# A change to a kernel

A Trainium2 kernel in Tile. Each change is traced through the code before it is run; then its result is given, and at the end why.

## The kernel

This version passes the check below. Parts that the changes do not touch are left out, as marked.

~~~python
import math
from contextlib import ExitStack
import numpy as np
import concourse.bass as bass
import concourse.tile as tile
from concourse import mybir
from concourse.masks import make_identity
F32 = mybir.dt.float32
I32 = mybir.dt.int32
U32 = mybir.dt.uint32
AF = mybir.ActivationFunctionType
ALU = mybir.AluOpType
AX = mybir.AxisListType
PSUM = bass.MemoryType.PSUM
DRAM = bass.MemoryType.DRAM
B = 16
S = 112
D = 256
T = B * S
SK = 375
CK = 125
NCH = SK // CK
G4 = 4
NG = B // G4
GC = G4 * S
NEG = -1.0e30
ALL_OFFSETS = list(range(41)) + [128, 96, 384]
OFFS = list(range(40, -1, -1)) + [96]
OFF_ROWS = [ALL_OFFSETS.index(o) for o in OFFS]
NOFF = len(OFFS)
PAD = 96
SKW = 152
class Kern:
    def __init__(self, ctx, tc, ins):
        self.tc, self.nc, self.ins = tc, tc.nc, ins
        nc = self.nc
        self.const = ctx.enter_context(tc.tile_pool(name="const", bufs=1))
        self.ps_pool = ctx.enter_context(tc.tile_pool(name="ps", bufs=8, space=PSUM))
        self.w_pool = ctx.enter_context(tc.tile_pool(name="w", bufs=6))
        self.bc_pool = ctx.enter_context(tc.tile_pool(name="bc", bufs=4))
        self.res_pool = ctx.enter_context(tc.tile_pool(name="res", bufs=1))
        self.dram = ctx.enter_context(tc.tile_pool(name="dram", bufs=1, space=DRAM))
# ... lines 43 to 56 left out
    def bank(self, name):
        return self.ps_pool.tile([128, 512], F32, tag="bank", name=name)
    def weight(self, name, k, n, src=None):
        t = self.w_pool.tile([128, 2048], F32, tag="w", name=f"w_{name}")
        v = t[:, : k * n].rearrange("p (k n) -> p k n", k=k)
        self.nc.sync.dma_start(out=v, in_=self.ins[name] if src is None else src)
        return v
    def brow(self, name, n=D):
        t = self.bc_pool.tile([128, 512], F32, tag="bc", name=f"bc_{name}")
# ... lines 66 to 70 left out
    def col(self, name):
        a, n = COL_AT[name]
        return self.cols_sb[:, a : a + n]
    def shp(self, name):
        a, n = SHAPE_AT[name]
        return self.shape_sb[:, a : a + n]
    def ev(self, out, in_):
        self.n_ev += 1
        if self.n_ev % 2:
            self.nc.vector.tensor_copy(out, in_)
        else:
            self.nc.scalar.copy(out, in_)
    def ev_affine(self, out, in_, scale, bias):
# ... lines 84 to 86 left out
        else:
            self.nc.scalar.activation(out, in_, AF.Identity, bias=bias, scale=scale)
    def transpose(self, out, in_):
        k = in_.shape[0]
        self.nc.tensor.transpose(out, in_, self.ident[:k, :k])
    def mm(self, out, pairs):
        n = len(pairs)
        for i, (l, r) in enumerate(pairs):
            self.nc.tensor.matmul(out, lhsT=l, rhs=r, start=i == 0, stop=i == n - 1)
    def rstd(self, wk, var, eps, name):
        p, n = var.shape
# ... lines 98 to 102 left out
    def stats(self, wk, srcs, name):
        n, p = len(srcs), srcs[0].shape[0]
        st = wk.tile([128, 8, 6], F32, tag="bn_st", bufs=3, name=f"st_{name}")
        mv = wk.tile([128, 8, 2], F32, tag="bn_mv", bufs=3, name=f"mv_{name}")
        for i, s in enumerate(srcs):
            self.nc.vector.bn_stats(st[:p, i, :], s)
            self.nc.vector.bn_aggr(mv[:p, i, :], st[:p, i, :])
        return mv[:p, :n, :]
    def layer_norm(self, wk, src, name, xT=None, nat=None, g=None, b=None, store=None, bufs=2):
        for q in range(NG):
            self.ln_group(
                wk, src, q, name, None if xT is None else xT[:, :, q * GC : (q + 1) * GC],
                None if nat is None else nat[:, q * G4 : (q + 1) * G4, :], g, b, store, bufs,
            )
    def ln_group(self, wk, src, q, name, xT=None, nat=None, g=None, b=None, store=None, bufs=2):
        nc = self.nc
        bs = range(q * G4, (q + 1) * G4)
        mv = self.stats(wk, [src[:, i, :] for i in bs], f"{name}{q}")
        rs = self.rstd(wk, mv[:, :, 1], 1e-5, f"{name}{q}")
        xn = nat
        if nat is None:
            xn = wk.tile([S, G4, D], F32, tag="ln_xn", bufs=bufs, name=f"xn_{name}{q}")
        for j, i in enumerate(bs):
            nc.vector.tensor_scalar(xn[:, j, :], src[:, i, :], mv[:, j, 0:1], rs[:, j : j + 1], ALU.subtract, ALU.mult)
        if store is not None:
            store(q, xn)
        if xT is None:
            return
        for kk in range(2):
            ps = self.bank(f"lnT_{name}{q}{kk}")
            for j in range(G4):
                self.transpose(ps[:, j * S : (j + 1) * S], xn[:, j, kk * 128 : (kk + 1) * 128])
            if g is None:
                self.ev(xT[:, kk, :], ps[:, :GC])
            else:
# ... lines 138 to 149 stand in the diff
    shape[axis] = n
# ... lines 151 to 262 stand in the diff
    sq = wk.tile([128, 16, 64], F32, tag="l2_sq", bufs=1, name=f"sq_{name}")
    for n in range(2):
        nc.scalar.activation(sq[:p, n * 8 : n * 8 + 8, :], banks[n][:p, :].rearrange("p (h d) -> p h d", h=8), AF.Square)
    ss = wk.tile([128, 16], F32, tag="l2_ss", bufs=3, name=f"ss_{name}")
    nc.vector.tensor_reduce(ss[:p], sq[:p], AX.X, ALU.add)
    nm = wk.tile([128, 16], F32, tag="l2_nm", bufs=3, name=f"nm_{name}")
    nc.gpsimd.tensor_tensor(nm[:p], ss[:p], K.phalf[:p], ALU.pow)
    nc.vector.tensor_scalar(nm[:p], nm[:p], 1e-12, None, ALU.max)
    nc.vector.reciprocal(nm[:p], nm[:p])
    for n in range(2):
        nc.vector.tensor_tensor(
            out[:, n * 8 : n * 8 + 8, :],
            banks[n][:p, :].rearrange("p (h d) -> p h d", h=8),
            bcast(nm[:p, n * 8 : n * 8 + 8], 2, 64),
            ALU.mult,
        )
def l0_xattn(K):
    nc, tc = K.nc, K.tc
    wq, wkk, wv = (K.weight(f"L0x_{n}", 2, 1024) for n in ("wq", "wk", "wv"))
    wo = K.weight("L0x_wo", 8, D)
    w1 = K.weight("L0x_w1", 2, 1024)
    w2 = K.weight("L0x_w2", 8, D)
    g1, b1, g2, b2 = (K.col(f"L0x_{n}") for n in ("ln1_g", "ln1_b", "ln2_g", "ln2_b"))
    bo_bc, bm_bc = K.brow("L0x_bo"), K.brow("L0x_b2")
    with tc.tile_pool(name="l0x", bufs=1) as w_all:
        Q = w_all.tile([S, B, D], F32, name="Q")
        x1 = w_all.tile([S, B, D], F32, name="x1")
        with tc.tile_pool(name="l0x_a", bufs=2) as wk:
            qnT = wk.tile([128, 2, T], F32, bufs=1, name="qnT")
# ... lines 292 to 294 left out
            K.layer_norm(wk, K.x, "l0xa", nat=Q)
            K.layer_norm(wk, Q, "l0xb", xT=qnT, g=g1, b=b1)
            for b in range(B):
                nc.gpsimd.tensor_tensor(x1[:, b, :], Q[:, b, :], bo_bc[:S, :], ALU.add)
            for b in range(B):
                cx = wk.tile([CK, NCH, D], F32, tag="cx", bufs=3, name=f"cx{b}")
                nc.sync.dma_start(out=cx, in_=K.ins["ctx"][b].rearrange("(c p) d -> p c d", p=CK))
                mv = K.stats(wk, [cx[:, c, :] for c in range(NCH)], f"cx{b}")
                rs = K.rstd(wk, mv[:, :, 1], 1e-5, f"cx{b}")
                for c in range(NCH):
                    nc.vector.tensor_scalar(cx[:, c, :], cx[:, c, :], mv[:, c, 0:1], rs[:, c : c + 1], ALU.subtract, ALU.mult)
# ... lines 306 to 311 left out
                kn, vn = [], []
# ... lines 313 to 319 left out
                    v = wk.tile([CK, 1024], F32, tag="vn", bufs=4, name=f"vn{b}{c}")
# ... lines 321 to 341 left out
                qT = wk.tile([128, 8, S], F32, tag="qT", name=f"qT{b}")
                oT = wk.tile([128, 8, S], F32, tag="oT", name=f"oT{b}")
# ... lines 344 to 356 left out
        with tc.tile_pool(name="l0x_m", bufs=2) as wk:
# ... lines 358 to 372 left out
def top2(K, wk, vals, name):
# ... lines 374 to 380 left out
    pr = wk.tile([S, 2], F32, tag="t2_pr", name=f"pr_{name}")
# ... lines 382 to 388 left out
def l0_ffn(K):
    nc, tc = K.nc, K.tc
    V = nc.vector
# ... lines 392 to 399 left out
    with tc.tile_pool(name="l0f", bufs=2) as wk, tc.tile_pool(name="l0f1", bufs=1) as w1:
        cst = w1.tile([128, K.ins["l0f_cols"].shape[1]], F32, name="cst")
        nc.sync.dma_start(out=cst, in_=K.ins["l0f_cols"])
        def shp(name):
            lo, n = L0F_AT[name]
            return cst[:, lo : lo + n]
# ... lines 406 to 424 left out
        for h in range(NH):
            X = wk.tile([128, M4, 32], F32, tag="X", bufs=1, name=f"X{h}")
            OH = wk.tile([64, 4, M4, 2], F32, tag="OH", bufs=1, name=f"OH{h}")
            P = wk.tile([128, M4, 2], F32, tag="P", bufs=1, name=f"P{h}")
            for g in range(2):
                q = 2 * h + g
                xT = wk.tile([128, 2, GC], F32, tag="xT", name=f"xT{q}")
# ... lines 432 to 434 left out
                for r in range(4):
                    eng = nc.sync if r % 2 else nc.scalar
# ... lines 437 to 442 left out
                idx, pr = top2(K, wk, lgs, f"u{q}")
# ... lines 444 to 496 left out
            for r in range(2):
                idx, pr = top2(K, wk, lgs[:, r, :], f"d{h}{r}")
# ... lines 499 to 540 left out
def l1_attn(K):
# ... lines 542 to 545 left out
    with tc.tile_pool(name="l1a", bufs=2) as wk, tc.tile_pool(name="l1a1", bufs=1) as w1:
# ... lines 547 to 549 left out
        xT = w1.tile([128, 2, T], F32, name="xT")
        h = w1.tile([128, B, S], F32, name="h")
        K.layer_norm(wk, K.x, "l1a", xT=xT)
        for q in range(NG):
# ... lines 554 to 564 left out
            hq = h[:, q * G4 : (q + 1) * G4, :].rearrange("p b s -> p (b s)")
            nc.vector.scalar_tensor_tensor(hq, ps[:, :GC], K.col("L1a_Bb"), s2, ALU.add, ALU.mult)
        k = 1
        while k < S:
            for q in range(NG):
                hq = h[:, q * G4 : (q + 1) * G4, :]
# ... lines 571 to 596 left out
    K.nc.sync.dma_start(out=t, in_=K.ins["ctxT"][:, :, b * SK : (b + 1) * SK])
# ... lines 598 to 600 left out
    K.nc.sync.dma_start(out=mi, in_=K.ins["mask"][b])
# ... lines 602 to 604 left out
def softmax_rows(K, wk, banks, scale, neg, name):
# ... lines 606 to 608 left out
    mx = wk.tile([S, n], F32, tag="sm_mx", bufs=3, name=f"mx_{name}")
    sm = wk.tile([S, n], F32, tag="sm_sm", bufs=3, name=f"sm_{name}")
    for i, ps in enumerate(banks):
        if neg is None:
            nc.vector.tensor_reduce(mx[:, i : i + 1], ps[:S, :SK], AX.X, ALU.max)
        else:
            nc.vector.tensor_tensor_reduce(
                out=e[:, i, :], in0=ps[:S, :SK], in1=neg, scale=1.0, scalar=-3.0e38,
                op0=ALU.add, op1=ALU.max, accum_out=mx[:, i : i + 1],
            )
    nc.vector.tensor_scalar(mx, mx, -scale, None, ALU.mult)
    for i, ps in enumerate(banks):
        src = ps[:S, :SK] if neg is None else e[:, i, :]
        nc.scalar.activation(e[:, i, :], src, AF.Exp, bias=mx[:, i : i + 1], scale=scale, accum_out=sm[:, i : i + 1])
    nc.vector.reciprocal(sm, sm)
    return e, sm
HROW = 16
def head16(ap):
    return ap.rearrange("p (h d) -> p h d", h=16)
def head_block(t, g):
    return t[:, 4 * g : 4 * g + 4, :].rearrange("p h d -> p (h d)")
def padded_tiles(K, pool, shape, name, behind=None):
    ts = [pool.tile(shape + [16, 32], F32, tag=f"{name}{i}", name=f"{name}{i}") for i in range(2)]
    for t in ts:
        K.nc.gpsimd.memset(t, 0.0)
        if behind is not None:
            at = (slice(None),) * (len(shape) + 1) + (slice(HROW, HROW + 1),)
            K.nc.gpsimd.memset(t[at], behind)
    return ts
def add_output_bias(K, wk, wo, bv, bo, name):
    bb = wk.tile([128, 2, S], F32, tag="bv_b", bufs=1, name=f"bvb_{name}")
    K.nc.vector.tensor_copy(bb, bcast(bv, 2, S))
    ps = K.bank(f"bo_{name}")
    K.mm(ps[:S, :D], [(bb[:, kk, :], wo[:, kk, :]) for kk in range(2)])
    K.nc.vector.tensor_tensor(bo[:S], bo[:S], ps[:S, :D], ALU.add)
    for b in range(B):
        K.nc.gpsimd.tensor_tensor(K.x[:, b, :], K.x[:, b, :], bo[:S], ALU.add)
def score_banks(K, qT, kT, g, name):
    banks = [K.bank(f"ha_s{name}{g}{j}") for j in range(4)]
    for j in range(4):
        at = slice(32 * j, 32 * j + 32)
        K.nc.tensor.matmul(banks[j][:S, :SK], lhsT=qT[at, g, :], rhs=kT[at, g, :], start=True, stop=True)
    return banks
def head_values(K, po, vp, eT, c, g):
    for j in range(4):
        K.nc.tensor.matmul(
            po[32 * j : 32 * j + 32, g * S : (g + 1) * S], lhsT=vp[:, c, 4 * g + j, :], rhs=eT[:, j, :],
            start=c == 0 and g == 0, stop=c == NCH - 1 and g == 3,
        )
def heads_finish(K, wk, po, wo, into, name):
    nc = K.nc
    oT = wk.tile([128, 4, S], F32, tag="hf_oT", name=f"hoT_{name}")
    nc.scalar.copy(oT.rearrange("p g s -> p (g s)"), po[:, :GC])
    ps = K.bank(f"hf_n{name}")
    for g in range(4):
        K.transpose(ps[:S, g * 128 : (g + 1) * 128], oT[:, g, :])
    pv = ps[:S, :].rearrange("p (h d) -> p h d", h=16)
    rs = wk.tile([S, 16], F32, tag="hf_rs", name=f"hrs_{name}")
    nc.vector.reciprocal(rs, pv[:, :, HROW])
    on = wk.tile([S, D], F32, tag="hf_on", name=f"hon_{name}")
    nc.vector.tensor_tensor(head16(on), pv[:, :, :16], bcast(rs, 2, 16), ALU.mult)
    ps = K.bank(f"hf_t{name}")
    for kk in range(2):
        K.transpose(ps[:, kk * S : (kk + 1) * S], on[:, kk * 128 : (kk + 1) * 128])
    o2 = wk.tile([128, 2, S], F32, tag="hf_o2", name=f"ho2_{name}")
    nc.scalar.copy(o2.rearrange("p k s -> p (k s)"), ps[:, : 2 * S])
    ps = K.bank(f"hf_w{name}")
    K.mm(ps[:S, :D], [(o2[:, kk, :], wo[:, kk, :]) for kk in range(2)])
    nc.vector.tensor_tensor(into, into, ps[:S, :D], ALU.add)
def zip_steps(*gens):
    last = [None] * len(gens)
    live = list(range(len(gens)))
    while live:
        for i in list(live):
            try:
                last[i] = next(gens[i])
            except StopIteration:
                live.remove(i)
    return last
def l1_xattn(K):
    nc, tc = K.nc, K.tc
    wq, wkk, wv = (K.weight(f"L1x_{n}", 2, D) for n in ("wq", "wk", "wv"))
    with tc.tile_pool(name="l1x", bufs=2) as wk:
        xT = wk.tile([128, 2, T], F32, bufs=1, name="xT")
        K.layer_norm(wk, K.x, "l1x", xT=xT)
        for q in range(NG):
            qT = wk.tile([128, 2, GC], F32, tag="qT", name=f"qT{q}")
            for m in range(2):
                ps = K.bank(f"l1x_q{q}{m}")
                K.mm(ps[:, :GC], [(wq[:, kk, m * 128 : (m + 1) * 128], xT[:, kk, q * GC : (q + 1) * GC]) for kk in range(2)])
                K.ev(qT[:, m, :], ps[:, :GC])
            for i in range(G4):
# ... lines 701 to 703 left out
                kT = wk.tile([128, 2, SK], F32, tag="kT", name=f"kT{b}")
                v = wk.tile([CK, NCH, D], F32, tag="v", name=f"v{b}")
                for m in range(2):
                    ps = K.bank(f"l1x_k{b}{m}")
                    K.mm(ps[:, :SK], [(wkk[:, kk, m * 128 : (m + 1) * 128], cT[:, kk, :]) for kk in range(2)])
                    K.ev(kT[:, m, :], ps[:, :SK])
                for c in range(NCH):
                    ps = K.bank(f"l1x_v{b}{c}")
                    K.mm(ps[:CK, :D], [(cT[:, kk, c * CK : (c + 1) * CK], wv[:, kk, :]) for kk in range(2)])
                    K.ev(v[:, c, :], ps[:CK, :D])
                ps = K.bank(f"l1x_s{b}")
                K.mm(ps[:S, :SK], [(qT[:, kk, i * S : (i + 1) * S], kT[:, kk, :]) for kk in range(2)])
# ... lines 716 to 720 left out
                K.ev(eT, ps[:CK, : NCH * S].rearrange("p (c s) -> p c s", c=NCH))
# ... lines 722 to 724 left out
class Sorted:
    def __init__(self, K, pool, E, name):
        self.K, self.E, self.name = K, E, name
        self.NT = (2 * T + E * 127) // 128
        self.xd = K.dram.tile([T, D], F32, name=f"{name}_xd")
        self.ys = K.dram.tile([self.NT * 128, D], F32, name=f"{name}_ys")
        self.shapes = pool.tile([128, K.ins["sort_cols"].shape[1]], F32, name=f"{name}_shapes")
        K.nc.sync.dma_start(out=self.shapes, in_=K.ins["sort_cols"])
    def shp(self, name):
        a, n = SORT_AT[name]
        return self.shapes[:, a : a + n]
    def store_rows(self, q, xn):
        self.K.nc.sync.dma_start(out=self.xd[q * GC : (q + 1) * GC, :].rearrange("(b s) d -> s b d", b=G4), in_=xn)
    def place(self, pool, tmp, i8, pr):
        K, E, NT, nm = self.K, self.E, self.NT, self.name
        V = K.nc.vector
        self.pr = pr
# ... lines 742 to 762 left out
        st = tmp.tile([128, E, 14], F32, name=f"{nm}_st")
        V.tensor_tensor(st, bcast(cu[:, B, :], 2, 14), bcast(self.shp("steps"), 1, E), ALU.is_gt)
# ... lines 765 to 775 left out
        V.tensor_tensor(te, bcast(en, 1, NT), bcast(self.shp("tiles")[:, :NT], 2, E), ALU.is_le)
# ... lines 777 to 790 left out
        V.tensor_tensor(up, bcast(sm[:, 0, :], 2, 13), bcast(self.shp("steps")[:S, 1:], 1, 2 * B), ALU.is_ge)
# ... lines 792 to 797 left out
        V.tensor_tensor(ot, bcast(sm[:, 1, :], 2, NT), bcast(self.shp("tiles")[:S, :NT], 1, 2 * B), ALU.is_equal)
        V.tensor_tensor(ot, ot, bcast(self.shp("token")[:S, :], 2, NT), ALU.mult)
        op = tmp.tile([S, 2 * B, 128], F32, name=f"{nm}_op")
        V.tensor_tensor(op, bcast(sm[:, 3, :], 2, 128), bcast(self.shp("rows")[:S, :], 1, 2 * B), ALU.is_equal)
        ps = K.bank(f"{nm}_list")
# ... lines 803 to 811 left out
        K, nm = self.K, self.name
# ... lines 813 to 816 left out
        ps = K.bank(f"{nm}_xT{t}")
        for kk in range(2):
            K.transpose(ps[:, kk * 128 : (kk + 1) * 128], xr[:, kk * 128 : (kk + 1) * 128])
        xT = wk.tile([128, 2, 128], F32, tag="so_xT", bufs=3, name=f"{nm}_xT{t}")
        K.ev(xT.rearrange("p k s -> p (k s)"), ps[:, :256])
        return xT
    def store(self, wk, t, ps, bias=None):
# ... lines 824 to 828 left out
        self.K.nc.sync.dma_start(out=self.ys[t * 128 : (t + 1) * 128, :], in_=y)
    def add(self, wk):
        K = self.K
# ... lines 832 to 860 left out
def l1_ffn(K):
    nc, tc = K.nc, K.tc
    wg = K.weight("L1f_wg", 2, 17)
    with tc.tile_pool(name="l1f", bufs=2) as wk, tc.tile_pool(name="l1f1", bufs=1) as w1:
        so = Sorted(K, w1, 16, "l1f")
        xT = w1.tile([128, 2, T], F32, name="xT")
        K.layer_norm(wk, K.x, "l1f", xT=xT, store=so.store_rows)
        ps = K.bank("l1f_lg")
# ... lines 869 to 872 left out
        mx = w1.tile([S, B], F32, name="mx")
# ... lines 874 to 882 left out
        i8, pr = top2_weights(K, w1, gt, True, "l1f")
# ... lines 884 to 914 left out
def l2_attn(K):
# ... lines 916 to 919 left out
    with tc.tile_pool(name="l2a", bufs=2) as wk, tc.tile_pool(name="l2a1", bufs=1) as w1:
# ... lines 921 to 924 left out
        for i in range(2):
            lefts.append(w1.tile([64, GC], F32, tag=f"left{i}", name=f"left{i}"))
            nc.gpsimd.memset(lefts[i], 0.0)
            nc.gpsimd.memset(lefts[i][:8, :], 1.0)
            rights.append(w1.tile([64, G4, 8, S], F32, tag=f"right{i}", name=f"right{i}"))
# ... lines 930 to 932 left out
            frs.append(w1.tile([S, 8, 64], F32, tag=f"fr{i}", name=f"fr{i}"))
# ... lines 934 to 936 left out
        xT = w1.tile([128, 2, T], F32, name="xT")
# ... lines 938 to 952 left out
            mx = wk.tile([8, G4], F32, tag="mx", name=f"mx{q}")
# ... lines 954 to 977 left out
            oT = wk.tile([128, 4, S], F32, tag="oT", name=f"oT{b}")
# ... lines 979 to 986 left out
            on = wk.tile([S, D], F32, tag="on", name=f"on{b}")
# ... lines 988 to 1006 left out
        ahead = None
# ... lines 1008 to 1020 left out
def l2_xattn(K):
# ... lines 1022 to 1024 left out
    wo = K.weight("L2x_wo", 2, D)
    with tc.tile_pool(name="l2x", bufs=2) as wk, tc.tile_pool(name="l2x1", bufs=1) as w1:
        vps = padded_tiles(K, w1, [CK, NCH], "vp", behind=1.0)
        kps = padded_tiles(K, w1, [CK, NCH], "kp")
        qps = padded_tiles(K, w1, [S], "qp")
        xT = w1.tile([128, 2, T], F32, name="xT")
        K.layer_norm(wk, K.x, "l2x", xT=xT, bufs=1)
        add_output_bias(K, wk, wo, K.col("L2x_vb"), K.brow("L2x_bo"), "l2x")
        for kk in range(2):
# ... lines 1034 to 1036 left out
        def project(b):
            cT = load_context(K, wk, b)
            kv = wk.tile([CK, NCH, 2, D], F32, tag="kv", name=f"kv{b}")
            kp, vp, qp = kps[b % 2], vps[b % 2], qps[b % 2]
            for c in range(NCH):
                ps = K.bank(f"l2x_kv{b}{c}")
                K.mm(ps[:CK, :], [(cT[:, kk, c * CK : (c + 1) * CK], wkv[:, kk, :]) for kk in range(2)])
                nc.vector.tensor_tensor(kv[:, c].rearrange("p f d -> p (f d)"), ps[:CK, :], bkv[:CK], ALU.add)
            yield
            ps = K.bank(f"l2x_q{b}")
            K.mm(ps[:S, :D], [(xT[:, kk, b * S : (b + 1) * S], wq[:, kk, :]) for kk in range(2)])
            qn = wk.tile([S, D], F32, tag="qn", name=f"qn{b}")
            nc.vector.tensor_tensor(qn, ps[:S, :D], bq[:S], ALU.add)
            mq = K.stats(wk, [qn], f"l2x_q{b}")
            rq = K.rstd(wk, mq[:, :, 1], 1e-6, f"l2x_q{b}")
            mv = K.stats(wk, [kv[:, c, f, :] for c in range(NCH) for f in range(2)], f"l2x_kv{b}")
            rs = K.rstd(wk, mv[:, :, 1], 1e-6, f"l2x_kv{b}")
            nc.vector.tensor_scalar(qp[:, :, :16], head16(qn), mq[:, 0, 0:1], rq[:, 0:1], ALU.subtract, ALU.mult)
            for c in range(NCH):
                for f, (t, eng) in enumerate(((kp, nc.vector), (vp, nc.gpsimd))):
                    i = 2 * c + f
                    eng.tensor_scalar(t[:, c, :, :16], head16(kv[:, c, f, :]), mv[:, i, 0:1], rs[:, i : i + 1], ALU.subtract, ALU.mult)
            yield
            ps = K.bank(f"l2x_qT{b}")
            qT = wk.tile([128, 4, S], F32, tag="qT", name=f"qT{b}")
            for g in range(4):
                K.transpose(ps[:, g * S : (g + 1) * S], head_block(qp, g))
            for g in range(4):
                nc.scalar.activation(qT[:, g, :], ps[:, g * S : (g + 1) * S], AF.Identity, bias=qb[:, g : g + 1], scale=qs[:, g : g + 1])
            kT = wk.tile([128, 4, SK], F32, tag="kT", name=f"kT{b}")
            for g in range(4):
                ps = K.bank(f"l2x_kT{b}{g}")
                for c in range(NCH):
                    K.transpose(ps[:, c * CK : (c + 1) * CK], head_block(kp[:, c], g))
                nc.scalar.activation(kT[:, g, :], ps[:, :SK], AF.Identity, bias=kb[:, g : g + 1], scale=ks[:, g : g + 1])
                if g % 2:
                    yield
            yield qT, kT, vp, load_mask(K, wk, b)
# ... lines 1075 to 1080 left out
                mx = wk.tile([S, 2, 4], F32, tag="mx", bufs=3, name=f"mx{b}{g}")
# ... lines 1082 to 1111 left out
def l2_ffn(K):
    nc, tc = K.nc, K.tc
    wr = K.weight("L2f_wr", 2, 8)
    with tc.tile_pool(name="l2f", bufs=2) as wk, tc.tile_pool(name="l2f1", bufs=1) as w1:
# ... lines 1116 to 1119 left out
        with tc.tile_pool(name="l2f_r", bufs=1) as wr1:
            xT = wr1.tile([128, 2, T], F32, name="xT")
# ... lines 1122 to 1158 left out
def l3_generate(K, pool, wg):
    nc = K.nc
    K.l3w, K.l3b = {}, {}
# ... lines 1162 to 1169 left out
        K.l3w[n] = pool.tile([128, k, m], F32, tag=f"l3w_{n}", name=f"l3w_{n}")
    K.l3b["col"] = pool.tile([128, 12], F32, tag="l3b_col", name="l3b_col")
    for n in ("ca", "cp", "cm"):
        K.l3b[n] = pool.tile([128, D], F32, tag=f"l3b_{n}", name=f"l3b_{n}")
    cc = K.col("L3a_bcol").rearrange("p (f n) -> p f n", f=4)
    tmp = wg.tile([128, 12], F32, tag="tmpc", name="l3tmpc")
    for lo, hi, n in ((0, 4, "ca"), (4, 12, "cf")):
        combine(K.l3b["col"][:, lo:hi], [cc[:, i, lo:hi] for i in range(4)], K.col(f"L3a_{n}_Wl_b"), tmp[:, lo:hi])
    for n in ("ca", "cp", "cm"):
        yield
        st = wg.tile([128, 4, 512], F32, tag="st", name=f"str_{n}")
# ... lines 1181 to 1184 left out
    for n, k, m in L3A_W:
        flat = K.l3w[n].rearrange("p k n -> p (k n)")
        for lo in range(0, k * m, 512):
            yield
            st = wg.tile([128, 4, 512], F32, tag="st", name=f"st_{n}{lo}")
# ... lines 1190 to 1192 left out
def l3_attn(K):
    nc, tc = K.nc, K.tc
    ws, bias = K.l3w, K.l3b
    with tc.tile_pool(name="l3a", bufs=2) as wk, tc.tile_pool(name="l3a1", bufs=1) as w1:
# ... lines 1197 to 1200 left out
        vps = [w1.tile([S, 16, 32], F32, tag=f"vp{i}", name=f"vp{i}") for i in range(2)]
# ... lines 1202 to 1208 left out
            nc.vector.tensor_scalar(qb[:, p, :], bias["col"][:, 0:2], par[:, p : p + 1], None, ALU.mult)
        hT, qz, kT = {}, {}, {}
        def project(q):
            at = slice(q * G4, (q + 1) * G4)
            K.ln_group(wk, K.x, q, "l3aa", nat=hs[:, at, :])
            yield
            hT[q] = wk.tile([128, 2, GC], F32, tag="hT", name=f"hT{q}")
            K.ln_group(wk, hs, q, "l3ab", xT=hT[q], g=K.col("L3a_ln1_g"), b=K.col("L3a_ln1_b"))
            for b in range(q * G4, (q + 1) * G4):
                nc.gpsimd.tensor_tensor(hs[:, b, :], hs[:, b, :], bias["cp"][:S], ALU.add)
            yield
            qz[q] = wk.tile([128, 2, 2, GC], F32, tag="qz", name=f"qz{q}")
            kT[q] = wk.tile([128, 2, GC], F32, tag="kT", name=f"kT{q}")
            for m in range(4):
                ps = K.bank(f"l3a_qk{q}{m}")
                K.mm(ps[:, :GC], [(ws["ca"][:, kk, m * 128 : (m + 1) * 128], hT[q][:, kk, :]) for kk in range(2)])
                if m < 2:
                    nc.vector.tensor_scalar(qz[q][:, 0, m, :], ps[:, :GC], par[:, 0:1], qb[:, 0, m : m + 1], ALU.mult, ALU.add)
                    nc.scalar.activation(qz[q][:, 1, m, :], ps[:, :GC], AF.Identity, bias=qb[:, 1, m : m + 1], scale=par[:, 1:2])
                else:
                    nc.scalar.activation(kT[q][:, m - 2, :], ps[:, :GC], AF.Identity, bias=bias["col"][:, m : m + 1])
                yield
        es, pos = {}, {}
        def weights(b, hf):
# ... lines 1233 to 1243 left out
            for u, ps in enumerate(banks):
                pv = ps[:S, :GC].rearrange("p (h s) -> p h s", h=4)
                nc.vector.copy_predicated(pv, bcast(tri, 1, 4), low.rearrange("p (h s) -> p h s", h=4))
                mx = wk.tile([S, 2, 4], F32, tag="mx", bufs=4, name=f"mx{b}{hf}{u}")
# ... lines 1248 to 1253 left out
        def values(b, hf):
            q, i = divmod(b, G4)
            vp = vps[b % 2]
# ... lines 1257 to 1295 left out
        for k, (b, hf) in enumerate(units):
# ... lines 1297 to 1311 left out
def l3_xattn(K):
    nc, tc = K.nc, K.tc
    wq, wkk, wv = (K.weight(f"L3x_{n}", 2, m) for n, m in (("wq", 512), ("wk", 512), ("wv", D)))
    wo = K.weight("L3x_wo", 2, D)
    bq, bk = K.col("L3x_bq"), K.col("L3x_bk")
    with tc.tile_pool(name="l3x", bufs=2) as wk, tc.tile_pool(name="l3x1", bufs=1) as w1:
        vps = padded_tiles(K, w1, [CK, NCH], "vp", behind=1.0)
        shifts = padded_tiles(K, w1, [S], "shift")
        xT = w1.tile([128, 2, T], F32, name="xT")
# ... lines 1321 to 1323 left out
        def first(b):
            q, i = divmod(b, G4)
            if i == 0:
                qTs[q] = wk.tile([128, 4, GC], F32, tag="qT", name=f"qT{q}")
# ... lines 1328 to 1331 left out
            qT = qTs[q][:, :, i * S : (i + 1) * S]
            cT = load_context(K, wk, b)
            kT = wk.tile([128, 4, SK], F32, tag="kT", name=f"kT{b}")
            vp = vps[b % 2]
# ... lines 1336 to 1341 left out
            mx = wk.tile([S, 16], F32, tag="mx", name=f"mx{b}")
# ... lines 1343 to 1358 left out
        def second(b, q2, kT, vp):
            po = K.bank(f"l3x_o{b}")
# ... lines 1361 to 1383 left out
        for b in range(B):
            steps = [second(b, *ready)]
# ... lines 1386 to 1388 left out
def l3_ffn(K):
    nc, tc = K.nc, K.tc
    with tc.tile_pool(name="l3f_w", bufs=2) as wt:
        ones = wt.tile([128, 128], F32, name="ones")
        nc.vector.memset(ones, 1.0)
        def ternary(name, k, n):
# ... lines 1395 to 1398 left out
            nc.vector.tensor_reduce(sm[:, 16:17], sm[:, 0:16], AX.X, ALU.add)
# ... lines 1400 to 1404 left out
            lo = wt.tile([128, 2048], F32, tag="lo", name=f"lo_{name}")
            nc.vector.tensor_scalar(lo, wf, sm[:, 19:20], None, ALU.is_lt)
            nc.vector.scalar_tensor_tensor(wf, wf, sm[:, 18:19], lo, ALU.is_gt, ALU.subtract)
# ... lines 1408 to 1410 left out
    with tc.tile_pool(name="l3f", bufs=2) as wk, tc.tile_pool(name="l3f1", bufs=1) as w1:
        xT = w1.tile([128, 2, T], F32, name="xT")
        K.layer_norm(wk, K.x, "l3f", xT=xT)
        lw, lb = K.col("L3f_ln_w"), K.col("L3f_ln_b")
        for q in range(NG):
            hn = wk.tile([S, G4, 1024], F32, tag="hn", name=f"hn{q}")
            for i in range(G4):
                b = q * G4 + i
                st = wk.tile([S, 2, 6], F32, tag="st", name=f"st{b}")
                mv = wk.tile([S, 2], F32, tag="mv", name=f"mv{b}")
                for n in range(2):
# ... lines 1422 to 1424 left out
                    nc.vector.bn_stats(st[:, n, :], hn[:, i, n * 512 : (n + 1) * 512])
                nc.vector.bn_aggr(mv, st)
                rs = K.rstd(wk, mv[:, 1:2], 1e-5, f"l3f{b}")
                nc.vector.tensor_scalar(hn[:, i, :], hn[:, i, :], mv[:, 0:1], rs, ALU.subtract, ALU.mult)
# ... lines 1429 to 1434 left out
            for i in range(G4):
                ps = K.bank(f"l3f_o{q}{i}")
                K.mm(ps[:S, :D], [(hT[:, m, i * S : (i + 1) * S], wpj[:, m, :]) for m in range(8)])
                K.add_to_x(q * G4 + i, ps[:S, :D])
PHASES = [l0_attn, l0_xattn, l0_ffn, l1_attn, l1_xattn, l1_ffn, l2_attn, l2_xattn, l2_ffn, l3_attn, l3_xattn, l3_ffn]
ROWS = []
COL_AT = {}
SHAPE_AT = {}
SORT_AT = {}
L0F_AT = {}
def lay_w(w):
    w = np.asarray(w)
    o, i = w.shape
# ... lines 1448 to 1458 stand in the diff
    p[:, :16] = w.reshape(16, 16, -1)
    return lay_w(p.reshape(512, -1))
def lay_heads_col(v, behind=0.0):
    p = np.zeros((16, 32), np.float32)
    p[:, :16] = np.asarray(v).reshape(16, 16)
    p[:, HROW] = behind
    return lay_col(p.reshape(-1))
def layout(x):
    f = np.float32
    a = {}
    ROWS.clear()
    COL_AT.clear()
    SHAPE_AT.clear()
    SORT_AT.clear()
    L0F_AT.clear()
    rows, cols, shapes, sorts, l0f = [], [], [], [], []
    def row(name, v):
        ROWS.append(name)
        rows.append(np.asarray(v).reshape(1, D))
    def col(name, v):
        COL_AT[name] = (sum(c.shape[1] for c in cols), v.shape[1])
        cols.append(v)
    def shape(name, v, at=SHAPE_AT, to=shapes):
        full = np.zeros((128, v.shape[1]), f)
        full[: v.shape[0]] = v
        at[name] = (sum(c.shape[1] for c in to), v.shape[1])
        to.append(full)
    def sort(name, v):
        shape(name, v, SORT_AT, sorts)
    a["x"] = np.asarray(x["x"])
# ... lines 1489 to 1499 stand in the diff
        a[f"L0x_{n}"] = lay_w(np.asarray(x[f"L0_xattn_{n}"]).T)
    for n in ("wo", "w2"):
        a[f"L0x_{n}"] = lay_w(np.asarray(x[f"L0_xattn_{n}"]).T)
    for n in ("ln1_g", "ln1_b", "ln2_g", "ln2_b", "b1"):
        col(f"L0x_{n}", lay_col(x[f"L0_xattn_{n}"]))
    row("L0x_bo", x["L0_xattn_bo"])
    row("L0x_b2", x["L0_xattn_b2"])
    p = "L0_ffn_"
    a["L0f_wup"] = lay_w(x[p + "W_up"])
    w = np.tile(np.asarray(x[p + "W_down"]).reshape(64, 64, 64).transpose(1, 2, 0), (2, 1, 1))
    for i in range(2):
        a[f"L0f_wdown{i}"] = np.ascontiguousarray(w[:, i * 32 : (i + 1) * 32, :])
    for n in "AB":
        t = [np.asarray(x[p + f"{n}_{d}"]).reshape(64, 2048) for d in ("up", "down")]
        a[f"L0f_tab{n}"] = np.ascontiguousarray(np.concatenate(t))[:, None]
    col("L0f_sup", np.tile(np.asarray(x[p + "scale_up"])[None], (128, 1)))
    col("L0f_sdown", np.tile(np.asarray(x[p + "scale_down"])[None], (128, 1)))
    n_, p_ = np.arange(112)[:, None], np.arange(128)[None]
    for name, v in (
        ("ones", np.ones((128, 128), f)),
        ("expert", np.arange(128)[:, None] % 64),
        ("perm4", n_ == np.arange(112)[None] % 28 * 4 + np.arange(112)[None] // 28),
        ("mod4", n_ % 4 == p_ // 32),
        ("fourth", n_ // 4 == np.arange(28)[None]),
        ("bup", np.tile(np.asarray(x[p + "bias_up"]).reshape(64, 64), (2, 1))),
        ("bdown", np.tile(np.asarray(x[p + "bias_down"]).reshape(32, 32), (4, 1))),
    ):
        shape(name, v.astype(f), L0F_AT, l0f)
    p = "L1_attn_"
    a["L1a_s1"], a["L1a_s2"], a["L1a_b"] = lay_w(x[p + "s_w1"]), lay_w(x[p + "s_w2"]), lay_w(x[p + "B_w"])
    a["L1a_c"], a["L1a_d"], a["L1a_g"] = lay_w(x[p + "C_w"]), lay_w(x[p + "D_w"]), lay_w(x[p + "g_w"])
    A = np.asarray(x[p + "A"])
    a["L1a_A"] = np.ascontiguousarray(np.stack([A, A.T], 1))
    for n, m in (("sb1", "s_b1"), ("sb2", "s_b2"), ("Bb", "B_b")):
        col(f"L1a_{n}", lay_col(x[p + m]))
    for n, m in (("Cb", "C_b"), ("Db", "D_b"), ("gb", "g_b")):
        row(f"L1a_{n}", x[p + m])
    a["ctxT"] = np.ascontiguousarray(np.asarray(x["ctx_1024"]).reshape(B * SK, 2, 128).transpose(2, 1, 0))
    a["mask"] = np.asarray(x["mask_BxSxS2_ik0"])
    for n in "qkv":
        a[f"L1x_w{n}"] = lay_w(x[f"L1_xattn_W{n}"])
    p = "L1_ffn_"
    a["L1f_wg"] = lay_w(np.concatenate([np.asarray(x[p + "Wg"]), np.asarray(x[p + "Wsg"])]))
    a["L1f_sgate"], a["L1f_sup"], a["L1f_sdown"] = (lay_w(x[p + n]) for n in ("Ws_gate", "Ws_up", "Ws_down"))
    a["L1f_e"] = np.stack([
        np.concatenate([lay_w(x[p + "We_gate"][e]), lay_w(x[p + "We_up"][e]), lay_w(x[p + "We_down"][e]).reshape(128, 2, 128)], 1)
        for e in range(16)
    ])
    shape("iota16", np.tile(np.arange(16, dtype=f)[None], (128, 1)))
# ... lines 1549 to 1578 left out
    sort("steps", np.tile(128.0 * np.arange(14, dtype=f)[None], (128, 1)))
    sort("rows", np.tile(np.arange(128, dtype=f)[None], (128, 1)))
    sort("tiles", np.tile(np.arange(44, dtype=f)[None], (128, 1)))
# ... lines 1582 to 1588 left out
    bias = {n: [np.asarray(v) for v in (x[p + n + "_sub_b"][0], x[p + n + "_sub_b"][1], x[p + n + "_W_b"], x[p + n + "_B_b"])] for n in ("ca", "cp", "cf", "cm")}
# ... lines 1590 to 1616 left out
def program(tc, ins, out, phases):
    with ExitStack() as ctx:
        K = Kern(ctx, tc, ins)
# ... lines 1620 to 1622 left out
        for phase in phases:
            if phase in (l2_ffn, l3_attn) and not hasattr(K, "l3pool"):
# ... lines 1625 to 1627 left out
                if phase is l3_attn:
                    with tc.tile_pool(name="l3g", bufs=2) as wg:
# ... lines 1630 to 1635 left out
def kernel(**inputs):
# ... lines 1637 to 1639 left out
    arrays, ins = {}, {}
    for name, v in layout(inputs).items():
        arrays[f"in_{name}"] = v
        ins[name] = nc.dram_tensor(f"in_{name}", v.shape, mybir.dt.from_np(v.dtype), kind="ExternalInput").ap()
# ... lines 1644 to 1647 left out
~~~

## The check

Each version is built for the chip and then run in the instruction-level simulator with its race detector on. The run must end, and the outputs must be finite and agree with the reference within bounds. A version can fail by a data race, a semaphore race, a deadlock, NaN or inf, wrong values, a read of memory that it has not written, or a refusal by the build. The simulator fills memory that was never written with NaN and refuses most reads of bytes that still belong to an earlier tile. Tile gives a tile its slot at its first write; tiles of one tag take their slots in the order in which the code first writes them, while other ready work may be reordered; a deadlock over slots is found when the kernel is built. The race detector takes semaphore waits and drains, with what follows from them, as order. Queue order serves between TensorE's matmuls and transposes, except in the row-tile case below; on another engine it does not order a compute instruction's write after an earlier compute instruction's read, whatever the distance. It also counts as data races, when nothing orders them, two engines on one PSUM bank and 32-partition quadrant, reads included; two matmuls from different row tiles of one tiling mode into one bank and quadrant; and two Pool instructions in which different Q7 cores both read or both write the same 16 partitions, the cores being counted from each operand's start partition. A wait on an engine's compute instruction covers its earlier compute instructions. Most reads of SBUF or PSUM bytes last written under another tensor's name are refused, padding included.

## Change 1, to the kernel above

~~~diff
--- before.py
+++ after.py
@@ -138,12 +138,6 @@
                 self.ev_affine(xT[:, kk, :], ps[:, :GC], g[:, kk : kk + 1], b[:, kk : kk + 1])
     def add_to_x(self, b, ps):
         self.nc.vector.tensor_tensor(self.x[:, b, :], self.x[:, b, :], ps, ALU.add)
-    def heads_out(self, wk, po, w, name):
-        oT = wk.tile([128, GC], F32, tag="ho_oT", bufs=2, name=f"hoT_{name}")
-        self.ev(oT, po[:, :GC])
-        pj = self.bank(f"ho_{name}")
-        self.mm(pj[:S, :D], [(oT[:, hq * S : (hq + 1) * S], w[:, hq, :]) for hq in range(4)])
-        return pj[:S, :D]
 def bcast(ap, axis, n):
     a = ap.unsqueeze(axis)
     shape = list(a.shape)
@@ -151,112 +145,127 @@
     return a.to_broadcast(shape)
 def l0_attn(K):
     nc, tc = K.nc, K.tc
+    V = nc.vector
     wqkv = [K.weight(f"L0a_qkv{kk}", 1, 768) for kk in range(2)]
-    wout = K.weight("L0a_out", 4, D)
-    skew = K.dram.tile([2, 64, S * (SKW + 1)], F32, name="skew")
+    wout = K.weight("L0a_out", 2, D)
+    NB = (NOFF + 7) // 8
+    slots = [K.dram.tile([16, S * (SKW + 1)], F32, name=f"skew{i}") for i in range(4)]
     with tc.tile_pool(name="l0a", bufs=2) as wk, tc.tile_pool(name="l0a1", bufs=1) as w1:
-        zero = w1.tile([128, 1071], F32, name="zero")
-        nc.vector.memset(zero, 0.0)
-        nc.scalar.dma_start(
-            out=skew.rearrange("s n e -> (s n) e").rearrange("p (r e) -> p r e", r=16),
-            in_=bcast(zero, 1, 16),
-        )
+        zero = w1.tile([112, 2448], F32, name="zero")
+        V.memset(zero, 0.0)
+        for slot in slots:
+            nc.scalar.dma_start(out=slot.rearrange("n (r e) -> (n r) e", r=7), in_=zero)
         ew = w1.tile([128, NOFF], F32, name="ew")
-        nc.vector.tensor_scalar(ew, K.col("L0a_embed"), 1.0, 0.25, ALU.add, ALU.mult)
-        R = w1.tile([128, 2, NOFF, 32], F32, name="R")
-        head = K.shp("head16x2").rearrange("p (f h) -> p f h", f=2)
+        V.tensor_scalar(ew, K.col("L0a_embed"), 1.0, 0.25, ALU.add, ALU.mult)
+        R = w1.tile([128, 2, NOFF // 2, 2, 32], F32, name="R")
+        head = K.shp("head16x4").rearrange("p (f x h) -> p f x h", f=2, x=2)
         for hf in range(2):
-            nc.vector.tensor_tensor(R[:, hf], bcast(ew, 2, 32), bcast(head[:, hf, :], 1, NOFF), ALU.mult)
+            for x in range(2):
+                e = ew.rearrange("p (a x) -> p a x", x=2)[:, :, x]
+                V.tensor_tensor(R[:, hf, :, x, :], bcast(e, 2, 32), bcast(head[:, hf, x, :], 1, NOFF // 2), ALU.mult)
         bias = w1.tile([S, 16, NOFF], F32, name="bias")
         nc.sync.dma_start(out=bias, in_=K.ins["L0a_pos"].to_broadcast([S, 16, NOFF]))
-        nc.vector.tensor_tensor(bias, bias, bcast(K.shp("band")[:S, :], 1, 16), ALU.add)
-        gain = w1.tile([S, 16], F32, name="gain")
-        nc.sync.dma_start(out=gain, in_=K.ins["L0a_gain"].to_broadcast([S, 16]))
-        xT = w1.tile([128, 2, T], F32, name="xT")
-        K.layer_norm(wk, K.x, "l0a", xT=xT)
-        for q in range(NG):
-            qT = wk.tile([128, 2, GC], F32, tag="qT", name=f"qT{q}")
-            kp = wk.tile([128, 2, G4, PAD + S], F32, tag="kp", name=f"kp{q}")
-            vn = wk.tile([S, G4, 16, 32], F32, tag="vn", bufs=1, name=f"vn{q}")
-            nc.gpsimd.memset(kp[:, :, :, :PAD], 0.0)
-            nc.gpsimd.memset(vn[:, :, :, 16:], 0.0)
+        V.tensor_tensor(bias, bias, bcast(K.shp("band")[:S, :], 1, 16), ALU.add)
+        for kk in range(2):
+            V.tensor_scalar(wout[:, kk, :], wout[:, kk, :], K.col("L0a_gain")[:, kk : kk + 1], None, ALU.mult)
+        vps = padded_tiles(K, w1, [S], "vp", behind=1.0)
+        prs = [w1.tile([128, 2, G4, S], F32, tag=f"pr{i}", name=f"pr{i}") for i in range(4)]
+        for t in prs:
+            nc.gpsimd.memset(t, 0.0)
+        xT, qT, kT, sT = {}, {}, {}, {}
+        def project(q):
+            xT[q] = wk.tile([128, 2, GC], F32, tag="xT", name=f"xT{q}")
+            K.ln_group(wk, K.x, q, "l0a", xT=xT[q])
+            yield
+            qT[q] = wk.tile([128, 2, G4, S], F32, tag="qT", name=f"qT{q}")
+            kT[q] = wk.tile([128, 2, G4, S], F32, tag="kT", name=f"kT{q}")
             for m in range(4):
                 ps = K.bank(f"l0a_qk{q}{m}")
-                K.mm(ps[:, :GC], [(wqkv[kk][:, 0, m * 128 : (m + 1) * 128], xT[:, kk, q * GC : (q + 1) * GC]) for kk in range(2)])
-                if m < 2:
-                    K.ev(qT[:, m, :], ps[:, :GC])
-                else:
-                    K.ev(kp[:, m - 2, :, PAD:], ps[:, :GC].rearrange("p (b s) -> p b s", b=G4))
-            for i in range(G4):
-                c = (q * G4 + i) * S
-                ps = K.bank(f"l0a_v{q}{i}")
-                K.mm(ps[:S, :D], [(xT[:, kk, c : c + S], wqkv[kk][:, 0, 512:768]) for kk in range(2)])
-                K.ev(vn[:, i, :, :16], ps[:S, :D].rearrange("p (h d) -> p h d", h=16))
-            sT = wk.tile([128, 11, GC], F32, tag="sT", bufs=1, name=f"sT{q}")
-            for c in range(11):
-                npq = min(4, NOFF - 4 * c)
+                K.mm(ps[:, :GC], [(wqkv[kk][:, 0, m * 128 : (m + 1) * 128], xT[q][:, kk, :]) for kk in range(2)])
+                nc.scalar.copy((qT if m < 2 else kT)[q][:, m % 2].rearrange("p b s -> p (b s)"), ps[:, :GC])
+                yield
+        def products(q):
+            sT[q] = wk.tile([128, NB, GC], F32, tag="sT", name=f"sT{q}")
+            for c in range(NB):
+                n = min(8, NOFF - 8 * c)
                 ps = K.bank(f"l0a_s{q}{c}")
-                prs = []
-                for hf in range(2):
-                    for pi in range(npq):
-                        p = 4 * c + pi
-                        off = OFFS[p]
-                        pr = wk.tile([128, G4, S], F32, tag="pr", bufs=6, name=f"pr{q}_{p}_{hf}")
-                        eng = nc.gpsimd if (2 * p + hf) % 3 == 2 else nc.vector
-                        eng.tensor_tensor(pr, qT[:, hf, :].rearrange("p (b s) -> p b s", b=G4), kp[:, hf, :, PAD - off : PAD - off + S], ALU.mult)
-                        nc.tensor.matmul(
-                            ps[32 * pi : 32 * pi + 32, :GC],
-                            lhsT=R[:, hf, p, :],
-                            rhs=pr.rearrange("p b s -> p (b s)"),
-                            start=hf == 0,
-                            stop=hf == 1,
-                        )
-                K.ev(sT[: 32 * npq, c, :], ps[: 32 * npq, :GC])
-            sc = wk.tile([S, G4, 16, NOFF], F32, tag="sc", bufs=1, name=f"sc{q}")
-            for i in range(G4):
-                for c4 in range(0, 11, 4):
-                    ps = K.bank(f"l0a_st{q}{i}{c4}")
-                    for c in range(c4, min(c4 + 4, 11)):
-                        npq = min(4, NOFF - 4 * c)
-                        K.transpose(ps[:S, (c - c4) * 128 : (c - c4) * 128 + 32 * npq], sT[: 32 * npq, c, i * S : (i + 1) * S])
-                    lo, hi = 4 * c4, min(4 * c4 + 16, NOFF)
-                    nc.vector.tensor_tensor(
-                        sc[:, i, :, lo:hi],
-                        ps[:S, : 32 * (hi - lo)].rearrange("p (o h) -> p h o", h=32)[:, :16, :],
-                        bias[:, :, lo:hi],
-                        ALU.add,
-                    )
-            sv = sc.rearrange("p b h o -> p (b h) o")
-            mx = wk.tile([S, G4 * 16], F32, tag="mx", name=f"mx{q}")
-            nc.vector.tensor_reduce(mx, sv, AX.X, ALU.max)
-            nc.vector.tensor_tensor(sv, sv, bcast(mx, 2, NOFF), ALU.subtract)
-            nc.scalar.activation(sv, sv, AF.Exp)
-            rg = wk.tile([S, G4, 16], F32, tag="rg", name=f"rg{q}")
-            rgf = rg.rearrange("p b h -> p (b h)")
-            nc.vector.tensor_reduce(rgf, sv, AX.X, ALU.add)
-            nc.vector.reciprocal(rgf, rgf)
-            nc.vector.tensor_tensor(rg, rg, bcast(gain, 1, G4), ALU.mult)
-            nc.vector.tensor_tensor(sv, sv, bcast(rgf, 2, NOFF), ALU.mult)
-            slot = skew[q % 2]
+                for p in range(8 * c, 8 * c + n):
+                    off, pi = OFFS[p], (p - 8 * c) // 2
+                    pr = prs[p % 4]
+                    V.tensor_tensor(pr[:, :, :, off:], qT[q][:, :, :, off:], kT[q][:, :, :, : S - off], ALU.mult)
+                    if p % 2 == 0:
+                        continue
+                    yield
+                    k = 0
+                    for x in range(2):
+                        for hf in range(2):
+                            nc.tensor.matmul(
+                                ps[32 * pi : 32 * pi + 32, :GC], lhsT=R[:, hf, p // 2, x, :],
+                                rhs=prs[(p - 1 + x) % 4][:, hf].rearrange("p b s -> p (b s)"), start=k == 0, stop=k == 3,
+                            )
+                            k += 1
+                nc.scalar.copy(sT[q][: 16 * n, c, :], ps[: 16 * n, :GC])
+        def finish(b):
+            q, i = divmod(b, G4)
+            sc = wk.tile([S, 16, NOFF], F32, tag="sc", name=f"sc{b}")
+            for c4 in range(0, NB, 4):
+                ps = K.bank(f"l0a_st{b}{c4}")
+                lo, hi = 8 * c4, min(8 * c4 + 32, NOFF)
+                for c in range(c4, min(c4 + 4, NB)):
+                    n = 16 * min(8, NOFF - 8 * c)
+                    K.transpose(ps[:S, (c - c4) * 128 : (c - c4) * 128 + n], sT[q][:n, c, i * S : (i + 1) * S])
+                V.tensor_tensor(sc[:, :, lo:hi], ps[:S, : 16 * (hi - lo)].rearrange("p (o h) -> p h o", h=16), bias[:, :, lo:hi], ALU.add)
+            mx = wk.tile([S, 16], F32, tag="mx", name=f"mx{b}")
+            V.tensor_reduce(mx, sc, AX.X, ALU.max)
+            V.tensor_tensor(sc, sc, bcast(mx, 2, NOFF), ALU.subtract)
+            nc.scalar.activation(sc, sc, AF.Exp)
+            yield
+            slot = slots[b % 4]
             diag = slot.rearrange("n (t c) -> t n c", c=SKW + 1)
             with nc.allow_non_contiguous_dma(reason="one offset apart from the band"):
-                nc.sync.dma_start(out=diag[:, :, 0:41], in_=sv[:, :, 0:41])
-                nc.sync.dma_start(out=diag[PAD - 1 : S - 1, :, SKW - 55 : SKW - 54], in_=sv[PAD:S, :, 41:42])
+                nc.sync.dma_start(out=diag[:, :, 0:41], in_=sc[:, :, 0:41])
+                nc.sync.dma_start(out=diag[PAD - 1 : S - 1, :, SKW - 55 : SKW - 54], in_=sc[PAD:S, :, 41:42])
             rows = slot[:, : S * SKW].rearrange("n (t c) -> t n c", c=SKW)
-            for i in range(G4):
-                b = q * G4 + i
-                po = K.bank(f"l0a_o{b}")
-                for hq in range(4):
-                    a = wk.tile([S, 4, S], F32, tag="a", bufs=3, name=f"a{b}_{hq}")
-                    nc.sync.dma_start(out=a, in_=rows[:, i * 16 + hq * 4 : i * 16 + hq * 4 + 4, 40:])
-                    ps = K.bank(f"l0a_t{b}{hq}")
-                    for h in range(4):
-                        K.transpose(ps[:S, h * S : (h + 1) * S], a[:, h, :])
-                    aT = wk.tile([S, 4, S], F32, tag="aT", name=f"aT{b}_{hq}")
-                    K.ev(aT, ps[:S, :GC].rearrange("p (h s) -> p h s", h=4))
-                    for h in range(4):
-                        K.mm(po[32 * h : 32 * h + 32, hq * S : (hq + 1) * S], [(vn[:, i, hq * 4 + h, :], aT[:, h, :])])
-                K.add_to_x(b, K.heads_out(wk, po, wout, f"l0a{b}"))
+            a = wk.tile([S, 16, S], F32, tag="a", name=f"a{b}")
+            for g in range(0, 16, 8):
+                nc.sync.dma_start(out=a[:, g : g + 8], in_=rows[:, g : g + 8, 40:])
+            yield
+            vp = vps[b % 2]
+            ps = K.bank(f"l0a_v{b}")
+            K.mm(ps[:S, :D], [(xT[q][:, kk, i * S : (i + 1) * S], wqkv[kk][:, 0, 512:768]) for kk in range(2)])
+            nc.scalar.copy(vp[:, :, :16], head16(ps[:S, :D]))
+            yield
+            yield
+            po = K.bank(f"l0a_o{b}")
+            for g in range(4):
+                ps = K.bank(f"l0a_t{b}{g}")
+                for h in range(4):
+                    K.transpose(ps[:S, h * S : (h + 1) * S], a[:, 4 * g + h, :])
+                aT = wk.tile([S, 4, S], F32, tag="aT", name=f"aT{b}_{g}")
+                nc.scalar.copy(aT.rearrange("p h s -> p (h s)"), ps[:S, :GC])
+                for j in range(4):
+                    K.mm(po[32 * j : 32 * j + 32, g * S : (g + 1) * S], [(vp[:, 4 * g + j, :], aT[:, j, :])])
+                yield
+            heads_finish(K, wk, po, wout, K.x[:, b, :], f"l0a{b}")
+        def finishes(q):
+            live, todo, n = [], [finish(q * G4 + i) for i in range(G4)], 0
+            while live or todo:
+                if todo and n % 4 == 0:
+                    live.append(todo.pop(0))
+                n += 1
+                for g in list(live):
+                    if next(g, live) is live:
+                        live.remove(g)
+                yield
+        zip_steps(project(0))
+        for q in range(NG):
+            steps = [products(q)]
+            if q + 1 < NG:
+                steps.append(project(q + 1))
+            if q:
+                steps.append(finishes(q - 1))
+            zip_steps(*steps)
+        zip_steps(finishes(NG - 1))
 def l2_normalise(K, wk, banks, out, name):
     nc = K.nc
     p = out.shape[0]
@@ -1448,11 +1457,6 @@
     return np.ascontiguousarray(w.T.reshape(i // 128, 128, o).transpose(1, 0, 2))
 def lay_col(v):
     return np.asarray(v).reshape(-1, 128).T
-def lay_heads_out(w):
-    w = np.asarray(w)
-    p = np.zeros((4, 4, 32, w.shape[1]), w.dtype)
-    p[:, :, :16] = w.reshape(4, 4, 16, -1)
-    return np.ascontiguousarray(p.reshape(4, 128, -1).transpose(1, 0, 2))
 def lay_heads_in(w):
     w = np.asarray(w)
     p = np.zeros((16, 32, w.shape[1]), w.dtype)
@@ -1489,11 +1493,12 @@
     w = lay_w(np.asarray(x["L0_attn_w_qkv"]).T)
     for kk in range(2):
         a[f"L0a_qkv{kk}"] = np.ascontiguousarray(w[:, kk : kk + 1, :])
-    a["L0a_out"] = lay_heads_out(x["L0_attn_w_out"])
+    a["L0a_out"] = lay_w(np.asarray(x["L0_attn_w_out"]).T)
     a["L0a_pos"] = np.ascontiguousarray(np.asarray(x["L0_attn_pos_bias"])[OFF_ROWS].T)[None]
-    a["L0a_gain"] = np.asarray(x["L0_attn_if_gain"])[None]
+    col("L0a_gain", lay_col(np.repeat(np.asarray(x["L0_attn_if_gain"]), 16)))
     col("L0a_embed", np.tile(np.asarray(x["L0_attn_scale_embed"])[OFF_ROWS].T, (8, 1)))
-    shape("head16x2", (np.arange(128)[:, None] // 16 + 8 * (np.arange(64) // 32)[None] == (np.arange(64) % 32)[None]).astype(f))
+    c = np.arange(128)[None]
+    shape("head16x4", (np.arange(128)[:, None] // 16 + 8 * (c // 64) + 16 * (c // 32 % 2) == c % 32).astype(f))
     shape("band", np.where(np.arange(S)[:, None] >= np.array(OFFS)[None], 0.0, NEG).astype(f))
     a["ctx"] = np.asarray(x["ctx_1024"])
     for n in ("wq", "wk", "wv", "w1"):
~~~

### Trace

1. Hunks in order.
   - `heads_out` is removed from `Kern`.
   - `l0_attn` is rewritten. `wout` has 2 slabs. Four DRAM tiles `slots` replace `skew`. `zero` becomes [112, 2448] and `R` is split by offset parity. `vps` come from `padded_tiles` and four `prs` are persistent. `xT`, `qT`, `kT` and `sT` become per-group tiles in `wk` (bufs=2). The work is cut into the generators `project`, `products`, `finish` and `finishes`, joined by `zip_steps`.
   - `lay_heads_out` is removed.
   - `layout` changes `L0a_out`, moves `L0a_gain` into the columns, and replaces `head16x2` by `head16x4`.

2. Is the output weight still the same matrix? The old layout split the rows of `w_out` as (4,4,16). `lay_w(w.T)` transposes back, so slab kk, partition p holds row kk*128+p. The gain column is `np.repeat(gain, 16)` laid by `lay_col`, so it multiplies row kk*128+p by gain of head (kk*128+p)//16. This agrees with `on`, whose column is 16*h+d.

3. Do `slots` get written everywhere? A slot is [16, 112*153] = [16, 17136]; r=7 gives e=2448 and 112 rows, which matches `zero`. A later batch rewrites the same diagonal positions, so what lies off the band stays zero.

4. Is `R` consistent with the score layout? `head16x4` puts a one where p//16 + 8f + 16x equals c%32, so output row is 32*pi + 16*x + head. Offset p is 8c+2pi+x, so the row is 16*(p-8c)+head. That fits the `"p (o h) -> p h o", h=16` read. NOFF is 42, NB is 6; chunk 5 has n=2, one pi, and copies and transposes 32 rows. The second `c4` trip fills 128+32=160 columns, which is 16*(42-32).

5. Is stale data in `prs` harmful? p=0 writes from column 40, p=4 from 36, so lower columns are zero at first. At p=41, offset 96, buffer 1 still has columns 3 to 95 from p=37; in the next group p=0 finds columns under 40 filled. These are finite, and they belong to t<off, where `band` adds -1e30 and exp gives zero. All four are memset first. This closes by `V.tensor_tensor(bias, bias, bcast(K.shp("band")...`.

6. PSUM groups in `products`: four matmuls for one pi accumulate in one quadrant with `start=k == 0`, and each pi is another quadrant. The zero region is the bank times the written quadrants, by the Trainium skill's page "PSUM — Partial Sum Buffer", so no pi clears another's. In `finish`, each `po` piece is a single start/stop matmul on its own columns; the data written earlier stays, since only bits are cleared.

7. Space: the per-partition tiles of the phase come to about 82176 bytes in `wk` and 41832 in `w1`, against about 123940 for the old phase. Growth is tens of bytes, plus a few hundred for the shape and column tables. No suspicion is kept.

8. Slots under interleaving, first for `finish`. One generator starts every 4 ticks and takes 9 nexts: scores, skew, v, an empty step, four value steps, the finish. Batch 0 runs at ticks 0–8, batch 1 at 4–12, batch 2 at 8–16, batch 3 at 12–20. `a` lives over relative ticks 1–7, so at most two are live with bufs=2. `sc` lives over 0–1. `vp` is used over 2–7 and alternates by b%2; batch 2 writes at tick 10, after tick 7. `po` lives over 4–8, so at most two; `products` holds one bank more. Eight banks are enough for that in code order.

9. Group tiles. For iteration q the loop runs `products(q)`, `project(q + 1)` and `finishes(q - 1)`.
   - `qT` and `kT`: written for q+1, read for q. Two live, two slots.
   - `sT`: written for q, read for q-1. Two live.
   - `xT`: written for q+1 by `project`; but who reads it last? `finish` does: `K.mm(ps[:S, :D], [(xT[q][:, kk, i * S : (i + 1) * S], wqkv[kk][:, 0, 512:768]) ...`, with q from `divmod(b, G4)`. So during iteration q, xT[q-1], xT[q] and xT[q+1] are all needed. The tag `"xT"` sits in `wk` with bufs=2 and no override.

10. Can the scheduler slip past this by running the readers first? Take q=1, `steps = [products(1), project(2), finishes(0)]`.
    - Tick 0: `project(2)` emits `ln_group`. Its transposes fill two banks, and the evacuations make the first write of xT[2]. This is the third tile of the tag, so it needs the slot of xT[0].
    - xT[0] is released only after all its readers: `l0a_v0` to `l0a_v3`, emitted by `finishes(0)` at ticks 2, 6, 10 and 14.
    - Tick 1: `project(2)` emits `l0a_qk20`, a matmul that reads xT[2] and makes the first write of its bank.
    - Tick 2: `l0a_qk21`, then in `finishes(0)` the matmul `l0a_v0` makes the first write of its own bank.
    
    All banks share the tag `"bank"`, and tiles of one tag are first written in code order. So the bank of `l0a_v0` is written after that of `l0a_qk20`. But `l0a_qk20` needs xT[2], xT[2] needs the release of xT[0], and that release needs `l0a_v0` through `l0a_v3`. The cycle closes.

11. Is there a way out through iteration 0? There q=0 runs only `products(0)` and `project(1)`: xT[0] and xT[1] fill both slots, and no `finish` has read xT[0] yet. The v projection is not done in `project`; it stands only in `finish`. So xT[0] is certainly still held at q=1, and no reordering of other ready work can break the bank order.

12. Remaining places: `heads_finish` divides by row HROW, filled from `behind=1.0`, so the sum of exponentials appears there. For t=0 offset 0 is in the band, so that sum is at least positive. DMA and skew indices keep the old arithmetic. No other fault appears.

13. Weighing: values, shapes and PSUM groups close. The `xT` tag is one slot short for a three-stage overlap, and the bank order turns the shortage into a cycle on every schedule. The forecast is a deadlock over slots, found when the kernel is built, at the first write of xT[2].

Verdict before the run: it deadlocks (chance of passing: 5 in 100).

### Result

The version deadlocked.

~~~text
DeadlockException: Deadlock detected!
Tile w_L0x_wo_2326 (needed by I-2327, InstDMACopy from kernel.py::62) is waiting for a slot of tag 'w' of pool 'w' (bufs=6); all of that tag's slots are held by w_L0a_out_94, w_L0a_qkv0_90, w_L0a_qkv1_92, w_L0x_wk_2322, w_L0x_wq_2320, w_L0x_wv_2324.
Tile bc_L2a_gamma_14793 (needed by I-14794, InstDMACopy from kernel.py::67) is waiting for a slot of tag 'bc' of pool 'bc' (bufs=4); all of that tag's slots are held by bc_L0x_b2_2334, bc_L0x_bo_2332, bc_L1a_Cb_11360, bc_L1a_gb_11364.
Tile xT2_381 (needed by I-406, InstTensorCopy from kernel.py::80) is waiting for a slot of tag 'xT' of pool 'l0a' (bufs=2); all of that tag's slots are held by xT0_138, xT1_192.
If the tiles on a line above must be live at the same time, raise bufs= for their tag or give some of them another tag.
  line 1650, in kernel: with tile.TileContext(nc) as tc:
~~~

## Trying a fix

Steps 9 to 11 found this fault. `xT2_381`, first written by the vector copy I-406 in `ev`, waits on `xT0_138` and `xT1_192`, with bufs=2 in `l0a`. The `w` and `bc` lines concern later phases queued behind it. Three stages need three slots.

~~~diff
--- before.py
+++ after.py
@@ -175,5 +175,5 @@
         xT, qT, kT, sT = {}, {}, {}, {}
         def project(q):
-            xT[q] = wk.tile([128, 2, GC], F32, tag="xT", name=f"xT{q}")
+            xT[q] = wk.tile([128, 2, GC], F32, tag="xT", bufs=3, name=f"xT{q}")
             K.ln_group(wk, K.x, q, "l0a", xT=xT[q])
             yield
~~~

With three slots xT[2] is written beside xT[0] and xT[1]; xT[3] takes the slot of xT[0], whose readers all stand in the iteration before. The other group tiles still need two. The third slot adds 3584 bytes per partition, taking the counted tiles from 124008 to 127592. With `w`, `bc` and x at 73728 that is 201320 of about 212992, so the left-out constants are the main risk. A race hidden by the build failure is the other. Chance of passing: 84 in 100.

The patched version passed the check.

The run confirms that a third slot closes the deadlock and that the space holds; it tests no smaller cure, and the patched version was not run on a chip. The patch cures the fault for the check and keeps the whole change, giving up 3584 bytes per partition. "whose readers all stand in the iteration before" is not exact: `l0a_qk00` to `l0a_qk03` read xT[0] before the loop. The size taken for x rests on left-out lines.

## Why change 1 failed

The deciding rule is the check's: tiles of one tag are first written in code order, and a tile gets its slot at its first write. A reader that would free a slot therefore cannot pass a blocked writer when its own bank comes later under tag `"bank"` than a bank whose first write needs the blocked tile. The message prints no bank line, so that link is likely and not shown.

Before the change `xT` was one [128, 2, T] tile in the bufs=1 pool `l0a1`; it held all groups and did not rotate, so a late v projection needed no extra slot.

On a chip. The build stops while the instructions are being ordered, so no program exists and nothing reaches a chip.

The trace in hindsight. Step 10 decided it, with step 9's count of three live tiles, and the forecast named the tile that the build reported. Its list of the readers of xT[0] leaves out `l0a_qk00` to `l0a_qk03`, which do not wait on xT[2], so the cycle stands. Step 1 says that `qT` and `sT` become per-group tiles in `wk`, but they were that already; of the tiles that it names, `xT` alone moves there from `w1`. Recounting finds the ticks, the nine nexts and the live ranges of step 8 right. Step 7's "82176 bytes in `wk`" is short: `bn_st` and `bn_mv` add 576+192=768, giving 82944. The old figure 123940 omits them too, so a growth of 68 holds; the `rstd` tiles stand in left-out lines. The patched version passes with only the slot count changed, so in the simulator, for the inputs run, the doubts of steps 2 to 6 close as well. No second fault showed.

To carry over. When a whole-phase tile becomes a rotating per-group tile in interleaved generators, list every reader, including late ones such as the v projection, and count the groups live at once against `bufs`. Then check whether another shared tag's first-write order lets those readers run before the blocked writer.
